# Hyperbolic attention head pipeline: squares redistributed over Pool, DVE and ACT, lags changed, DVE step reordered, output hand-off shifted

A Trainium2 kernel in raw Bass, reviewed for correctness before it was run.

## The reference

~~~python
import numpy as np
import jax
import jax.numpy as jnp
def _softmax(x, axis=-1):
    return jax.nn.softmax(x, axis=axis)
def _gelu(x):
    return jax.nn.gelu(x, approximate=True)
def _silu(x):
    return jax.nn.silu(x)
def _sigmoid(x):
    return jax.nn.sigmoid(x)
def _layernorm(x, axis=-1, eps=1e-05):
    m = jnp.mean(x, axis=axis, keepdims=True)
    v = jnp.var(x, axis=axis, keepdims=True)
    return (x - m) / jnp.sqrt(v + eps)
def _scatter_add(tgt, idx, src, axis=0):
    return tgt.at[idx].add(src)
def _segment_sum(src, seg, n):
    return jax.ops.segment_sum(src, seg, n)
kernel_name = 'mk_hybrid_d1_jaxref_r4_df23ad'
def setup_inputs(seed: int=0):
    np.random.seed(seed)
    _w = jnp.asarray
    def _L0_attn_a_setup():
        import jax, jax.numpy as jnp
        import numpy as np
        B, N, D, H, DH = (2, 512, 256, 16, 64)
        key = jax.random.key(seed)
        ks = jax.random.split(key, 5)
        x = jax.random.normal(ks[0], (B, N, D), dtype=jnp.float32)
        Wq = jax.random.normal(ks[1], (D, H * DH), dtype=jnp.float32) * 0.02
        Wk = jax.random.normal(ks[2], (D, H * DH), dtype=jnp.float32) * 0.02
        Wv = jax.random.normal(ks[3], (D, H * DH), dtype=jnp.float32) * 0.02
        Wo = jax.random.normal(ks[4], (H * DH, D), dtype=jnp.float32) * 0.02
        bo = jnp.zeros((D,), dtype=jnp.float32)
        return {'x': x, 'Wq': Wq, 'Wk': Wk, 'Wv': Wv, 'Wo': Wo, 'bo': bo}
    _L0_attn_a_in = _L0_attn_a_setup()
    def _L0_attn_b_setup():
        import jax, jax.numpy as jnp
        import numpy as np
        EPS = 1e-05
        def exp_map_at_origin(v, c):
            sqrt_c = jnp.sqrt(c)
            v_norm = jnp.maximum(jnp.linalg.norm(v, axis=-1, keepdims=True), EPS)
            return 1.0 / sqrt_c * jnp.tanh(sqrt_c * v_norm) * (v / v_norm)
        def log_map_at_origin(y, c):
            sqrt_c = jnp.sqrt(c)
            y_norm = jnp.maximum(jnp.linalg.norm(y, axis=-1, keepdims=True), EPS)
            y_norm_clamped = jnp.minimum(y_norm, 1.0 / sqrt_c - EPS)
            return 1.0 / sqrt_c * jnp.arctanh(sqrt_c * y_norm_clamped) * (y / y_norm)
        def poincare_distance(x, y, c):
            sqrt_c = jnp.sqrt(c)
            xns = jnp.sum(x * x, axis=-1, keepdims=True)
            yns = jnp.sum(y * y, axis=-1, keepdims=True)
            xy = jnp.einsum('bhsd,bhtd->bhst', x, y)
            xnsb = xns
            ynsb = jnp.swapaxes(yns, -2, -1)
            diff_norm_sq = xnsb - 2.0 * xy + ynsb
            denom = jnp.maximum((1.0 - c * xnsb) * (1.0 - c * ynsb), EPS)
            arg = jnp.maximum(1.0 + 2.0 * c * diff_norm_sq / denom, 1.0 + EPS)
            return 1.0 / sqrt_c * jnp.arccosh(arg)
        key = jax.random.key(seed)
        ks = jax.random.split(key, 5)
        B, S, D = (2, 256, 256)
        x = jax.random.normal(ks[0], (B, S, D), dtype=jnp.float32)
        scale = 0.02
        W_q = scale * jax.random.normal(ks[1], (D, D), dtype=jnp.float32)
        W_k = scale * jax.random.normal(ks[2], (D, D), dtype=jnp.float32)
        W_v = scale * jax.random.normal(ks[3], (D, D), dtype=jnp.float32)
        W_o = scale * jax.random.normal(ks[4], (D, D), dtype=jnp.float32)
        return {'x': x, 'W_q': W_q, 'W_k': W_k, 'W_v': W_v, 'W_o': W_o, 'log_c': jnp.zeros((), jnp.float32), 'beta': jnp.zeros((), jnp.float32), 'attention_bias': jnp.zeros((), jnp.float32)}
    _L0_attn_b_in = _L0_attn_b_setup()
    def _L0_ffn_setup():
        import jax, jax.numpy as jnp
        import numpy as np
        B, S, D, O, E, R = (8, 512, 256, 256, 8, 4)
        TOP_K = 2
        SCALING = 4.0 / 4.0
        key = jax.random.key(seed)
        k0, k1, k2, k3, k4 = jax.random.split(key, 5)
        hidden_states = jax.random.normal(k0, (B, S, D), dtype=jnp.float32)
        W_lin = jax.random.normal(k1, (O, D), dtype=jnp.float32) * 0.02
        b_lin = jnp.zeros((O,), dtype=jnp.float32)
        gate_w = jax.random.normal(k2, (E, D), dtype=jnp.float32) * 0.02
        left = jax.random.normal(k3, (E, D, R), dtype=jnp.float32) * 0.02
        right = jax.random.normal(k4, (E, R, O), dtype=jnp.float32) * 0.02
        return {'hidden_states': hidden_states, 'W_lin': W_lin, 'b_lin': b_lin, 'gate_w': gate_w, 'left': left, 'right': right}
    _L0_ffn_in = _L0_ffn_setup()
    _d = {'L0_attn_a_x': _L0_attn_a_in['x'], 'L0_attn_a_Wq': _L0_attn_a_in['Wq'], 'L0_attn_a_Wk': _L0_attn_a_in['Wk'], 'L0_attn_a_Wv': _L0_attn_a_in['Wv'], 'L0_attn_a_Wo': _L0_attn_a_in['Wo'], 'L0_attn_a_bo': _L0_attn_a_in['bo'], 'L0_attn_b_W_q': _L0_attn_b_in['W_q'], 'L0_attn_b_W_k': _L0_attn_b_in['W_k'], 'L0_attn_b_W_v': _L0_attn_b_in['W_v'], 'L0_attn_b_W_o': _L0_attn_b_in['W_o'], 'L0_attn_b_log_c': _L0_attn_b_in['log_c'], 'L0_attn_b_beta': _L0_attn_b_in['beta'], 'L0_attn_b_attention_bias': _L0_attn_b_in['attention_bias'], 'L0_ffn_W_lin': _L0_ffn_in['W_lin'], 'L0_ffn_b_lin': _L0_ffn_in['b_lin'], 'L0_ffn_gate_w': _L0_ffn_in['gate_w'], 'L0_ffn_left': _L0_ffn_in['left'], 'L0_ffn_right': _L0_ffn_in['right']}
    _x0 = _d['L0_attn_a_x']
    _d['L0_attn_a_x'] = jax.random.normal(jax.random.fold_in(jax.random.key(seed), 1), (2, 2048, 256), dtype=_x0.dtype)
    del _x0
    return _d
def reference(L0_attn_a_x, L0_attn_a_Wq, L0_attn_a_Wk, L0_attn_a_Wv, L0_attn_a_Wo, L0_attn_a_bo, L0_attn_b_W_q, L0_attn_b_W_k, L0_attn_b_W_v, L0_attn_b_W_o, L0_attn_b_log_c, L0_attn_b_beta, L0_attn_b_attention_bias, L0_ffn_W_lin, L0_ffn_b_lin, L0_ffn_gate_w, L0_ffn_left, L0_ffn_right):
    def _L0_attn_a_ref(x, Wq, Wk, Wv, Wo, bo):
        import jax, jax.numpy as jnp
        import numpy as np
        B, N, D, H, DH = (2, 512, 256, 16, 64)
        b, n, _ = x.shape
        scale = DH ** (-0.5)
        q = (x @ Wq).reshape(b, n, H, DH)
        k = (x @ Wk).reshape(b, n, H, DH)
        v = (x @ Wv).reshape(b, n, H, DH)
        base = (2.0 ** 8) ** (1.0 / H)
        slope = 1.0 / base ** jnp.arange(1, H + 1, dtype=jnp.float32)
        pos = jnp.arange(n, dtype=jnp.float32)
        bias = slope[:, None, None] * (pos[:, None] - pos[None, :])
        scores = jnp.einsum('bihd,bjhd->bhij', q, k) * scale + bias[None]
        causal = pos[:, None] >= pos[None, :]
        scores = jnp.where(causal[None, None], scores, jnp.float32(-1e+30))
        attn = jax.nn.softmax(scores, axis=-1)
        out = jnp.einsum('bhij,bjhd->bihd', attn, v).reshape(b, n, H * DH)
        return out @ Wo + bo
    def _L0_attn_b_ref(x, W_q, W_k, W_v, W_o, log_c, beta, attention_bias):
        import jax, jax.numpy as jnp
        import numpy as np
        EPS = 1e-05
        def exp_map_at_origin(v, c):
            sqrt_c = jnp.sqrt(c)
            v_norm = jnp.maximum(jnp.linalg.norm(v, axis=-1, keepdims=True), EPS)
            return 1.0 / sqrt_c * jnp.tanh(sqrt_c * v_norm) * (v / v_norm)
        def log_map_at_origin(y, c):
            sqrt_c = jnp.sqrt(c)
            y_norm = jnp.maximum(jnp.linalg.norm(y, axis=-1, keepdims=True), EPS)
            y_norm_clamped = jnp.minimum(y_norm, 1.0 / sqrt_c - EPS)
            return 1.0 / sqrt_c * jnp.arctanh(sqrt_c * y_norm_clamped) * (y / y_norm)
        def poincare_distance(x, y, c):
            sqrt_c = jnp.sqrt(c)
            xns = jnp.sum(x * x, axis=-1, keepdims=True)
            yns = jnp.sum(y * y, axis=-1, keepdims=True)
            xy = jnp.einsum('bhsd,bhtd->bhst', x, y)
            xnsb = xns
            ynsb = jnp.swapaxes(yns, -2, -1)
            diff_norm_sq = xnsb - 2.0 * xy + ynsb
            denom = jnp.maximum((1.0 - c * xnsb) * (1.0 - c * ynsb), EPS)
            arg = jnp.maximum(1.0 + 2.0 * c * diff_norm_sq / denom, 1.0 + EPS)
            return 1.0 / sqrt_c * jnp.arccosh(arg)
        B, S, D = x.shape
        H = 16
        dh = D // H
        c = jax.nn.softplus(log_c)
        beta_pos = jax.nn.softplus(beta)
        def split_heads(t):
            return jnp.transpose(t.reshape(B, S, H, dh), (0, 2, 1, 3))
        q_t = split_heads(x @ W_q.T)
        k_t = split_heads(x @ W_k.T)
        v_t = split_heads(x @ W_v.T)
        q_h = exp_map_at_origin(q_t, c)
        k_h = exp_map_at_origin(k_t, c)
        v_h = exp_map_at_origin(v_t, c)
        dist = poincare_distance(q_h, k_h, c)
        scores = -beta_pos * dist - attention_bias
        weights = jax.nn.softmax(scores, axis=-1)
        v_tan = log_map_at_origin(v_h, c)
        out_tan = jnp.einsum('bhst,bhtd->bhsd', weights, v_tan)
        out_hyp = exp_map_at_origin(out_tan, c)
        out_heads_tan = log_map_at_origin(out_hyp, c)
        concat = jnp.transpose(out_heads_tan, (0, 2, 1, 3)).reshape(B, S, D)
        return concat @ W_o.T
    def _L0_ffn_ref(hidden_states, W_lin, b_lin, gate_w, left, right):
        import jax, jax.numpy as jnp
        import numpy as np
        B, S, D, O, E, R = (8, 512, 256, 256, 8, 4)
        TOP_K = 2
        SCALING = 4.0 / 4.0
        bsz, seq, d_in = hidden_states.shape
        x = hidden_states.reshape(-1, d_in)
        logits = x @ gate_w.T
        scores = jax.nn.softmax(logits, axis=-1)
        weights, idx = jax.lax.top_k(scores, TOP_K)
        base = x @ W_lin.T + b_lin
        left_sel = left[idx]
        right_sel = right[idx]
        t = jnp.einsum('nd,nkdr->nkr', x, left_sel)
        out_k = jnp.einsum('nkr,nkro->nko', t, right_sel)
        lora = jnp.sum(weights[..., None] * out_k, axis=1) * SCALING
        return (base + lora).reshape(bsz, seq, -1)
    x = L0_attn_a_x
    x = x + _L0_attn_a_ref(_layernorm(x, axis=-1), L0_attn_a_Wq, L0_attn_a_Wk, L0_attn_a_Wv, L0_attn_a_Wo, L0_attn_a_bo)
    x = x + _L0_ffn_ref(_layernorm(x, axis=-1), L0_ffn_W_lin, L0_ffn_b_lin, L0_ffn_gate_w, L0_ffn_left, L0_ffn_right)
    x = x + _L0_attn_b_ref(_layernorm(x, axis=-1), L0_attn_b_W_q, L0_attn_b_W_k, L0_attn_b_W_v, L0_attn_b_W_o, L0_attn_b_log_c, L0_attn_b_beta, L0_attn_b_attention_bias)
    x = x + _L0_ffn_ref(_layernorm(x, axis=-1), L0_ffn_W_lin, L0_ffn_b_lin, L0_ffn_gate_w, L0_ffn_left, L0_ffn_right)
    return x
_drawn_inputs = setup_inputs
def setup_inputs(seed=0):
    import zlib
    import numpy as np
    out = dict(_drawn_inputs(seed))
    spreads = {'L0_attn_a_bo': (0.0, 0.1), 'L0_ffn_b_lin': (0.0, 0.1)}
    factors = {'L0_attn_a_Wq': 8.0,
     'L0_attn_a_Wk': 8.0,
     'L0_attn_b_W_q': 8.0,
     'L0_attn_b_W_k': 8.0,
     'L0_attn_b_W_v': 4.828,
     'L0_attn_b_W_o': 4.472,
     'L0_ffn_gate_w': 8.0,
     'L0_ffn_left': 8.0,
     'L0_ffn_right': 8.0}
    for name, (base, spread) in spreads.items():
        noise = np.random.default_rng([zlib.crc32(name.encode()), seed]).standard_normal(out[name].shape)
        drawn = base * np.exp(spread * noise) if base else spread * noise
        out[name] = jnp.asarray(drawn.astype(out[name].dtype))
    for name, factor in factors.items():
        out[name] = (out[name] * factor).astype(out[name].dtype)
    return out
~~~

## The kernel before

This version passed the check below.

Parts that the change does not touch are left out, as marked.

~~~python
from contextlib import ExitStack
import concourse.bass as bass
from concourse import mybir
F32 = mybir.dt.float32
F32R = mybir.dt.float32r
BF16 = mybir.dt.bfloat16
U32 = mybir.dt.uint32
ALU = mybir.AluOpType
ACT = mybir.ActivationFunctionType
AX = mybir.AxisListType
P = 128
BATCH, SEQ, D = 2, 2048, 256
TB = SEQ // P
NT = BATCH * TB
KC = D // P
LN_EPS = 1e-5
BANK = 512
class Env:
    pass
def make_env(nc, ctx):
    e = Env()
    e.ctx = ctx
    e.X = ctx.enter_context(nc.sbuf_tensor("X", [P, NT, D], F32))
    e.ident = ctx.enter_context(nc.sbuf_tensor("ident", [P, P], F32))
    e.ident_bf = ctx.enter_context(nc.sbuf_tensor("ident_bf", [P, P], BF16))
    e.mean = ctx.enter_context(nc.sbuf_tensor("ln_mean", [P, NT], F32))
    e.rstd = ctx.enter_context(nc.sbuf_tensor("ln_rstd", [P, NT], F32))
    e.ln_eps = ctx.enter_context(nc.sbuf_tensor("ln_eps", [P, 1], F32))
    e.psum = ctx.enter_context(nc.psum_tensor("psum", [P, 8 * BANK], F32))
    return e
def stage_load(nc, env, x):
    with ExitStack() as ctx:
        x_loaded = env.ctx.enter_context(nc.semaphore("x_loaded"))
        consts = env.ctx.enter_context(nc.semaphore("consts"))
# ... lines 35 to 52 left out
def stage_ln_stats(nc, env, name):
    with ExitStack() as ctx:
        stats = ctx.enter_context(nc.sbuf_tensor(f"{name}_stats", [P, NT, 6], F32))
        tmp = ctx.enter_context(nc.sbuf_tensor(f"{name}_tmp", [P, 4, NT], F32))
        stats_done = env.ctx.enter_context(nc.semaphore(f"{name}_stats_done"))
        step = env.ctx.enter_context(nc.semaphore(f"{name}_step"))
        var_done = env.ctx.enter_context(nc.semaphore(f"{name}_var_done"))
        std_done = env.ctx.enter_context(nc.semaphore(f"{name}_std_done"))
# ... lines 61 to 86 left out
E, R = 8, 4
NB_OUT = D + E + E * R
def stage_ffn(nc, env, name, w_cat, right_aug, out=None):
    RA = E * R + 1
    with ExitStack() as ctx:
        def sb(n, shape, dt=F32):
            return ctx.enter_context(nc.sbuf_tensor(f"{name}_{n}", shape, dt))
        def sem(n):
            return env.ctx.enter_context(nc.semaphore(f"{name}_{n}"))
# ... lines 96 to 126 left out
        def _(sp):
            sp.dma_start(wc[:, :, :], w_cat.rearrange("(c p) n -> p c n", p=P)).then_inc(w_loaded, 16)
            sp.dma_start(ra[:, :], right_aug).then_inc(w_loaded, 16)
            if out is not None:
                ov = out.rearrange("(t p) d -> p t d", p=P)
                for q in range(8):
# ... lines 133 to 143 left out
        def _(dve):
            n_chain = [0]
            def link(ins, per_iter, i, k):
                ins.then_inc(chain, 1)
                dve.wait_ge(chain, i * per_iter + k)
                dve.sem_inc(passed, 1)
            def normalize(t, j, first=False):
                if not first:
                    dve.wait_ge(xT_done, t - 1)
                nc.vector.tensor_scalar(xn[:, j, :], tile_of_X(t), env.mean[:, bass.ds(t, 1)],
                                        env.rstd[:, bass.ds(t, 1)], ALU.subtract, ALU.mult).then_inc(xn_done, 1)
            STEPS = 7
# ... lines 156 to 253 left out
HA, DH = 16, 64
PAIRS = HA // 2
IB = 256
NIB = SEQ // IB
SCALE = DH ** -0.5
NEG = -1e30
def stage_attn_a(nc, env, wqk, wv, wo, bo, slopes):
    UNITS = 2 * TB
# ... lines 262 to 268 left out
    NCH, NEV = chunk0[UNITS], evac0[UNITS]
    LAG = 2
    ROWS = 3
    NV, NQK = 4, 16
    NPROJ = NV + NQK
# ... lines 274 to 280 left out
    STEPS = UNITS + LAG + 4
    with ExitStack() as ctx:
        def sb(n, shape, dt=F32):
            return ctx.enter_context(nc.sbuf_tensor(f"a_{n}", shape, dt))
        def sem(n):
            return env.ctx.enter_context(nc.semaphore(f"a_{n}"))
# ... lines 287 to 325 left out
        def evacuate(eng, copy, u, g, dve_side):
            h, it = u % 2, u // 2
            il = it % 2
            for i, (a, z) in enumerate(evacs[u]):
# ... lines 330 to 332 left out
                eng.wait_ge(probT_done, g * NEV + e + 1)
                if it % 2 == 0 and i == 0 or (it % 2 == 0 and count(on_dve, e) == count(on_dve, evac0[u]) and dve_side):
                    if it >= 2:
                        eng.wait_ge(av_done, g * NIB + it // 2)
# ... lines 337 to 490 left out
        def _(pe):
            pe.wait_ge(mask_done, 2)
            with pe.Fori(0, BATCH) as b:
# ... lines 494 to 503 left out
                with pe.Fori(0, PAIRS) as hp:
# ... lines 505 to 527 left out
                    def scores(u):
                        it, h = u // 2, u % 2
                        rows = slice(it * P, (it + 1) * P)
                        for i, (a, z) in enumerate(chunks[u]):
# ... lines 532 to 534 left out
                            for s0 in range(a, z, BANK):
# ... lines 536 to 539 left out
                                last = nc.tensor.matmul(o, q_st[:, h, rows], k_lo[:, h, s0:s1], start=False,
                                                        stop=not last_one)
                                if last_one:
                                    last = nc.tensor.matmul(o[:, s1 - s0 - P:s1 - s0], env.ident_bf[:, :], mask[:, :],
# ... lines 544 to 553 left out
                                else:
                                    pe.wait_ge(act_evac, g * n_act + p + 1 - count(on_dve, p + 1))
                            else:
                                pe.wait_ge(dve_evac, g * n_dve)
                                pe.wait_ge(act_evac, g * n_act)
                            for jt in range(a, z):
                                last = nc.tensor.transpose(bank(4 + e % 2, (jt - a) * P, (jt - a + 1) * P),
                                                           srow[:, u % ROWS, jt * P:(jt + 1) * P], env.ident[:, :])
                            last.then_inc(probT_done, 1)
                    def product_with_v(ib):
                        e = evac0[4 * (ib + 1)]
                        pe.wait_ge(zrep_done, g * TB + 2 * (ib + 1))
                        if ib >= 2:
                            pe.wait_ge(x_added, b * TB + TB + g * NIB + ib - 1)
                        else:
                            pe.wait_ge(x_added, b * TB + TB + g * NIB)
                        for i in range(2):
                            last = nc.tensor.matmul(bank(6 + ib % 2, IB + i * P, IB + (i + 1) * P),
                                                    zrep[:, (2 * ib + i) % 4, :, :].rearrange("p h d -> p (h d)"),
                                                    env.ident[:, :], start=(i == 0), stop=True, skip_group_check=True)
                        last.then_inc(zT_done, 1)
                        pe.wait_ge(dve_evac, g * n_dve + count(on_dve, e))
                        pe.wait_ge(act_evac, g * n_act + e - count(on_dve, e))
                        for jt in range(2 * ib + 2):
                            lo = P if jt == 2 * ib + 1 else 0
                            for h in range(2):
                                last = nc.tensor.matmul(bank(6 + ib % 2, lo, IB)[h * DH:(h + 1) * DH, :],
                                                        v_sb[:, jt, h * DH:(h + 1) * DH], pT[:, h, jt, lo:IB],
                                                        start=(jt == 0), stop=(jt == 2 * ib + 1), skip_group_check=True)
                        last.then_inc(av_done, 1)
                    def out_projection(ib):
                        if ib == 0:
                            pe.wait_ge(wo_loaded, (g + 1) * 16)
                        pe.wait_ge(oT_done, g * NIB + ib + 1)
                        for i in range(2):
                            last = nc.tensor.matmul(bank(6 + ib % 2, i * IB, (i + 1) * IB),
                                                    oT[:, ib % 2, i * P:(i + 1) * P], wo_sb[:, :], start=True, stop=True,
                                                    skip_group_check=True)
                        last.then_inc(op_done, 1)
                    for s in range(STEPS):
                        if s < UNITS:
                            scores(s)
                        for ib in range(NIB):
                            if av_step[ib] == s:
                                product_with_v(ib)
                            if op_step[ib] == s:
                                out_projection(ib)
                        if 0 <= s - LAG < UNITS:
                            transposes(s - LAG)
HB, DB = 16, 16
GUARD = 1e-5
FLOOR = 1e-12
AUG = DB + 2
SPLITS = 7
Q_PARTS, K_PARTS = "hmlhmhl", "hmlmhlh"
KST = SPLITS * AUG
COLS = SEQ
NCHK = TB
HALF = COLS // 2
A_RING, Y_RING = 4, 8
BATCHED = 4
SQUARES = "PDAAPDAAPDDAPDAA"
AV_LAG = Y_RING + 1
D_LAG = 4
MAX_DIST = 14.4
def stage_attn_b(nc, env, w_qkv, w_o, scalars, ra_scratch, x_scratch):
    with ExitStack() as ctx:
        def sb(n, shape, dt=F32):
            return ctx.enter_context(nc.sbuf_tensor(f"b_{n}", shape, dt))
        def sem(n):
            return env.ctx.enter_context(nc.semaphore(f"b_{n}"))
        tok = sb("tok", [P, 3, TB, D])
        y_ring = sb("y_ring", [P, Y_RING // 2, COLS])
        x_ring = env.X[:, :, :].rearrange("p t d -> p (t d)").rearrange("p (s n) -> p s n", n=COLS)
        a_ring = sb("a_ring", [P, A_RING, COLS])
        xnT = y_ring[:, 0:KC, :]
        xn = y_ring[:, 2, :].rearrange("p (j d) -> p j d", d=D)[:, 0:4, :]
        w_in = y_ring[:, 3, 0:KC * 3 * D].rearrange("p (c n) -> p c n", c=KC)
        sq = a_ring[:, 0, 0:2 * 3 * D].rearrange("p (j n) -> p j n", j=2)
        osq = y_ring[:, 0:2, :].rearrange("p a n -> p (a n)")
        oT = y_ring[:, 2, 0:2 * D].rearrange("p (j n) -> p j n", j=2)
        wo_sb = y_ring[:, 3, 0:KC * D].rearrange("p (c n) -> p c n", c=KC)
        ra_rep = sb("ra_rep", [P, 2, SEQ])
        qT = sb("qT", [KST, 2, SEQ], BF16)
        kT = sb("kT", [KST, 2, SEQ], BF16)
        v_aug = sb("v_aug", [P, 2, TB, 32])
        cap = sb("cap", [P, 2, TB])
        aug = sb("aug", [P, 2, TB, AUG])
        stack = sb("stack", [P, 2, TB, SPLITS, AUG], BF16)
        arr = sb("arr", [P, 4, TB * HB])
        o_sb = sb("o_sb", [P, BANK])
        zinv = sb("zinv", [P, TB])
        sc = sb("sc", [P, 24])
        NS_Q, E_K, EN_K, CAP_K = range(4)
        tmp = a_ring[:, 0, :].rearrange("p (i n) -> p i n", n=TB * HB)
        nsq = a_ring[:, 1, 0:3 * TB * HB].rearrange("p (i n) -> p i n", n=TB * HB)
        ons = a_ring[:, 2, 0:3 * TB * HB].rearrange("p (i n) -> p i n", n=TB * HB)
        raT = a_ring[:, 3, 0:2 * P].rearrange("p (c k) -> p c k", c=2)
        names = ("scal_loaded scal chain w_loaded wo_loaded zeroed xn_done xT_done xT_copied proj_done tok_copied "
                 "sq_done nsq_done root_all x_all th_all ra_done raT_done raT_copied ra_stored ra_loaded0 ra_loaded1 factors_done "
                 "pool_step stack_done grpT_done grp_copied "
                 "x_saved x_back v_ready scores_done scores_read a_ready sq_A sq_D sq_P root_done sum_done ln_done w_done av_done "
                 "o_copied oT_done o_done osq_done osum_done oroot_done o_scaled loT_done loT_copied out_done "
                 "x_added gz_done arr_freed passed").split()
        S = {n: sem(n) for n in names}
        block = ctx.enter_context(nc.Block())
        def bank(i, a=0, b=BANK):
            return env.psum[:, i * BANK + a:i * BANK + b]
        def half_ps(j):
            return env.psum[:, j * 2 * BANK:(j + 1) * 2 * BANK]
        (LOGC, BETA, C, SC, NEG_S, SHIFT, XMAX, ONE, MINUS1, C2, NEG_C) = range(11)
        def col(i, n=1):
            return sc[:, i:i + n]
        def slot(ring, k):
            return k % ring
        def y_slot(k):
            s = k % Y_RING
            return y_ring[:, s, :] if s < Y_RING // 2 else x_ring[:, s - Y_RING // 2, :]
        def av(n):
            return n + Y_RING
        def summed(n):
            return n + A_RING
        def squared(g, k):
            return g * SQUARES.count(SQUARES[k]) + SQUARES[:k].count(SQUARES[k])
        def square_by(eng, engine, name, g, k):
            if SQUARES[k] != name:
                return
            eng.wait_ge(S["a_ready"], g * NCHK + k + 1)
            eng.wait_ge(S["av_done"], g * NCHK + k + 1)
            a = a_ring[:, slot(A_RING, k), :]
            engine.tensor_tensor(y_slot(k), a, a, ALU.mult).then_inc(S["sq_" + name], 1)
        @block.sync
        def _(sp):
            sp.dma_start(sc[:, LOGC:BETA + 1], scalars.to_broadcast([P, 2])).then_inc(S["scal_loaded"], 16)
            with sp.Fori(0, BATCH) as b:
# ... lines 689 to 698 left out
                def load_ra(h, j):
                    g = b * HB + h
                    if not (isinstance(h, int) and h < 2):
                        sp.wait_ge(S["scores_read"], (g - 1) * 2 * NCHK)
                    else:
                        sp.wait_ge(S["scores_read"], b * HB * 2 * NCHK)
                    src = ra_scratch[bass.ds(b, 1)].rearrange("a (t h) k -> (a h) t k", h=HB)[bass.ds(h, 1)]
                    sp.dma_start(ra_rep[:, j, :].rearrange("p (t k) -> p t k", k=P), src.to_broadcast([P, TB, P])
# ... lines 707 to 721 left out
        def _(pool):
# ... lines 723 to 727 left out
            PREP = 20
            def prep(b, h, j, squares=False):
                g = b * HB + h
                todo = [k for k in range(NCHK) if SQUARES[k] == "P"] if squares else []
                early = [k for k in todo if k < NCHK // 2 - 1]
                every = PREP // (len(early) + 1)
                n = [0]
                def step(ins):
                    n[0] += 1
                    ins.then_inc(S["pool_step"], 1)
                    if todo and todo[0] in early and n[0] % every == 0:
                        square_by(pool, nc.gpsimd, "P", g - 1, todo.pop(0))
                def sync():
                    pool.wait_ge(S["pool_step"], g * PREP + n[0])
# ... lines 742 to 744 left out
                def toks(i):
                    return tok[:, i, :, :].rearrange("p t (h d) -> p t h d", d=DB)[:, :, bass.ds(h, 1), :].rearrange(
                        "p t a d -> p t (a d)")
                if not (isinstance(h, int) and h < 2):
                    pool.wait_ge(S["scores_read"], (g - 1) * 2 * NCHK)
                    pool.sem_inc(S["passed"], 1)
                step(nc.gpsimd.tensor_copy(cap[:, j, :].unsqueeze(2), of(CAP_K)))
# ... lines 752 to 774 left out
                while todo:
                    square_by(pool, nc.gpsimd, "P", g - 1, todo.pop(0))
                if not (isinstance(h, int) and h < 2):
                    pool.wait_ge(S["av_done"], av((g - 1) * NCHK))
                    pool.sem_inc(S["passed"], 1)
                nc.gpsimd.tensor_copy(v_aug[:, j, :, 0:DB], toks(2)).then_inc(S["v_ready"], 1)
            with pool.Fori(0, BATCH) as b:
# ... lines 782 to 790 left out
                for k in range(NCHK):
                    square_by(pool, nc.gpsimd, "P", b * HB + HB - 1, k)
        @block.vector
        def _(dve):
# ... lines 795 to 799 left out
            T = 11
            dve.sem_inc(S["sum_done"], A_RING)
            dve.wait_ge(S["scal_loaded"], 16)
            link(nc.vector.memset(col(ONE), 1.0))
# ... lines 804 to 834 left out
            FACTORS = 24
# ... lines 836 to 842 left out
            with dve.Fori(0, BATCH) as b:
# ... lines 844 to 869 left out
                chained(nc.vector.reciprocal(tmp[:, 7, :], x2[:, 1, :]))
                nc.vector.reciprocal(ons[:, 2, :], x2[:, 0, :]).then_inc(S["ra_done"], 1)
                chained(nc.vector.tensor_scalar(arr[:, E_K, :], tmp[:, 7, :], col(C2), None, ALU.mult))
                nc.vector.tensor_tensor(arr[:, EN_K, :], n2[:, 1, :], arr[:, E_K, :], ALU.mult)
                chained(nc.vector.tensor_tensor(f2[:, 1, :], f2[:, 1, :], arr[:, E_K, :], ALU.mult))
                chained(nc.vector.tensor_scalar(f2[:, 1, :], f2[:, 1, :], -2.0, None, ALU.mult))
                chained(nc.vector.reciprocal(tmp[:, 2, :], tmp[:, 2, :]))
                chained(nc.vector.tensor_scalar(tmp[:, 2, :], tmp[:, 2, :], col(XMAX), 1.0, ALU.mult, ALU.min))
                for i, f in enumerate((3, 4, 2)):
                    dst = tok[:, i, :, :].rearrange("p t n -> p (t n)").rearrange("p (n d) -> p n d", d=DB)
                    chained(nc.vector.tensor_tensor(dst, dst, tmp[:, f, :].unsqueeze(2).to_broadcast([P, TB * HB, DB]),
                                                    ALU.mult))
                dve.sem_inc(S["factors_done"], 1)
                def root_sum(g, k):
                    n = g * NCHK + k
                    dve.wait_ge(S["root_done"], n + 1)
                    kk = k % NCHK
                    y = y_slot(kk)
                    nc.vector.tensor_tensor(y, a_ring[:, slot(A_RING, kk), :], y, ALU.add).then_inc(S["sum_done"], 1)
                def argument(g, k, j):
                    a = a_ring[:, slot(A_RING, k), :]
                    dve.wait_ge(S["sum_done"], g * NCHK + k + 1)
                    for s in range(2):
                        dve.wait_ge(S["scores_done"], g * 2 * NCHK + 2 * k + s + 1)
                        nc.vector.scalar_tensor_tensor(out=a[:, s * HALF:(s + 1) * HALF],
                                                       in0=ra_rep[:, j, s * HALF:(s + 1) * HALF], scalar=cap[:, j, k:k + 1],
                                                       in1=half_ps(s), op0=ALU.min, op1=ALU.mult).then_inc(S["scores_read"], 1)
                def clamp(g, k):
                    a = a_ring[:, slot(A_RING, k), :]
                    dve.wait_ge(S["scores_read"], g * 2 * NCHK + 2 * k + 2)
                    nc.vector.tensor_scalar(a, a, 1.0, 1.0 + GUARD, ALU.add, ALU.max).then_inc(S["a_ready"], 1)
                def group_copied(g, i, j):
                    dve.wait_ge(S["grpT_done"], g * 4 + i + 1)
                    dst = (qT, kT)[i // 2][:, j, (i % 2) * 1024:(i % 2 + 1) * 1024]
                    nc.vector.tensor_copy(dst, bank(6 + (i + 1) % 2).bitcast(BF16)[0:KST, :]).then_inc(S["grp_copied"], 1)
                def out_copy(g):
                    dve.wait_ge(S["av_done"], av((g + 1) * NCHK))
                    dve.wait_ge(S["oT_done"], g)
                    nc.vector.tensor_copy(o_sb[:, :], out_bank(g_par)).then_inc(S["o_copied"], 1)
                def out_scale(g, h):
                    dve.wait_ge(S["oT_done"], g + 1)
                    o = bank(6).rearrange("p (c i d) -> p i c d", c=4, i=4)
                    z = zinv[:, :].rearrange("p (i c) -> p i c", c=4)
                    nc.vector.reciprocal(z.unsqueeze(3), o[:, :, :, DB:DB + 1]).then_inc(S["arr_freed"], 1)
                    dve.wait_ge(S["arr_freed"], g + 1)
                    for i in range(4):
                        dst = t3(tok[:, 0, 4 * i:4 * i + 4, :])[:, :, bass.ds(h, 1), :].rearrange("p t a d -> p t (a d)")
                        last = nc.vector.tensor_tensor(dst, o[:, i, :, 0:DB],
                                                       z[:, i, :].unsqueeze(2).to_broadcast([P, 4, DB]), ALU.mult)
                        last.then_inc(S["o_done"], 1)
                def out_bank(par):
                    return bank(4 + par)
                for i in range(4):
                    group_copied(b * HB, i, 0)
                dve.wait_ge(S["grp_copied"], b * HB * 4 + 4)
                def head(h, j, first, last):
                    nonlocal g_par
                    g = b * HB + h
                    dve.wait_ge(S[f"ra_loaded{j}"], (g - j) * 8 + 16)
                    dve.wait_ge(S["pool_step"], g * 20 + 20)
                    for k in range(NCHK):
                        if k >= D_LAG or not first:
                            root_sum(g, k - D_LAG)
                        argument(g, k, j)
                        clamp(g, k)
                        if k % BATCHED == BATCHED - 1:
                            for m in range(k + 1 - BATCHED, k + 1):
                                square_by(dve, nc.vector, "D", g, m)
                        if not first and k == 9:
                            g_par = 1 - j
                            out_copy(g - 1)
                        if not first and k == 11:
                            out_scale(g - 1, h - 1)
                        if not last and 12 <= k < 16:
                            group_copied(g + 1, k - 12, 1 - j)
                g_par = 0
                dve.wait_ge(S["x_saved"], (b + 1) * 64)
                head(0, 0, True, False)
                with dve.Fori(0, HB // 2 - 1) as i:
                    head(i * 2 + 1, 1, False, False)
                    head(i * 2 + 2, 0, False, False)
                head(HB - 1, 1, False, True)
                g = b * HB + HB
                for k in range(NCHK - D_LAG, NCHK):
                    root_sum(g, k - NCHK)
                g_par = 1
                out_copy(g - 1)
                out_scale(g - 1, HB - 1)
                dve.wait_ge(S["o_done"], g * 4)
                o_all = tok[:, 0, :, :].rearrange("p t n -> p (t n)")
                dve.wait_ge(S["av_done"], av(g * NCHK))
                nc.vector.tensor_tensor(osq, o_all, o_all, ALU.mult).then_inc(S["osq_done"], 1)
                dve.wait_ge(S["osq_done"], b + 1)
                nc.vector.reduce_sum(ons[:, 0, :], osq.rearrange("p (n d) -> p n d", d=DB), AX.X).then_inc(S["osum_done"], 1)
                dve.wait_ge(S["oroot_done"], b + 1)
                chained(nc.vector.tensor_scalar(ons[:, 1, :], ons[:, 1, :], col(SC), 1e-30, ALU.mult, ALU.max))
                chained(nc.vector.reciprocal(ons[:, 0, :], ons[:, 1, :]))
                chained(nc.vector.tensor_scalar(ons[:, 1, :], ons[:, 0, :], col(XMAX), 1.0, ALU.mult, ALU.min))
                o3 = o_all.rearrange("p (n d) -> p n d", d=DB)
                nc.vector.tensor_tensor(o3, o3, ons[:, 1, :].unsqueeze(2).to_broadcast([P, TB * HB, DB]), ALU.mult
                                        ).then_inc(S["o_scaled"], 1)
                for t in range(TB):
                    dve.wait_ge(S["out_done"], b * TB + t + 1)
                    dve.wait_ge(S["x_back"], (b + 1) * 64)
                    xt = env.X[:, bass.ds(b * TB + t, 1), :].rearrange("p a d -> p (a d)")
                    nc.vector.tensor_tensor(xt, bank(2 + t % 2, 0, D), xt, ALU.add).then_inc(S["x_added"], 1)
                while base[1] < FACTORS:
                    chained(nc.vector.tensor_copy(col(T + 10), col(ONE)))
                assert base[1] == FACTORS, base[1]
                dve.wait_ge(S["x_added"], (b + 1) * TB)
        @block.scalar
        def _(act):
            act.wait_ge(S["gz_done"], 1)
            T = 11
            nc.scalar.activation(col(T + 2, 2), col(T, 2), ACT.Exp).then_inc(S["scal"], 1)
            act.wait_ge(S["scal"], 1)
            nc.scalar.activation(col(T + 4, 2), col(T + 2, 2), ACT.Ln, bias=col(ONE)).then_inc(S["scal"], 1)
            act.wait_ge(S["gz_done"], 2)
            nc.scalar.activation(col(SC), col(C), ACT.Sqrt).then_inc(S["scal"], 1)
            act.wait_ge(S["gz_done"], 3)
            nc.scalar.activation(col(T + 9), col(T + 7), ACT.Ln).then_inc(S["scal"], 1)
            with act.Fori(0, BATCH) as b:
                act.wait_ge(S["x_added"], b * TB)
                for q in range(TB // 4):
                    act.wait_ge(S["xT_done"], b * TB + 4 * q + 4)
                    for c in range(KC):
                        nc.scalar.activation(xnT[:, c, q * BANK:(q + 1) * BANK], bank(4 + c), ACT.Copy
                                             ).then_inc(S["xT_copied"], 1)
                for t in range(TB):
                    act.wait_ge(S["proj_done"], b * TB + t + 1)
                    ps = half_ps(t % 2)[:, 0:3 * D]
                    if t >= 2:
                        act.wait_ge(S["nsq_done"], b * TB + t - 1)
# ... lines 1003 to 1012 left out
                def square(g, k):
                    if SQUARES[k] != "A":
                        return
                    act.wait_ge(S["a_ready"], g * NCHK + k + 1)
                    act.wait_ge(S["av_done"], g * NCHK + k + 1)
                    nc.scalar.activation(y_slot(k), a_ring[:, slot(A_RING, k), :], ACT.Square).then_inc(S["sq_A"], 1)
                def root(g, k):
                    act.wait_ge(S["sq_" + SQUARES[k]], squared(g, k) + 1)
                    nc.scalar.activation(y_slot(k), y_slot(k), ACT.Sqrt, bias=col(MINUS1)).then_inc(S["root_done"], 1)
                def log(g, k):
                    act.wait_ge(S["sum_done"], summed(g * NCHK + k + 1))
                    nc.scalar.activation(y_slot(k), y_slot(k), ACT.Ln).then_inc(S["ln_done"], 1)
                def weight(g, k):
                    act.wait_ge(S["ln_done"], g * NCHK + k + 1)
                    nc.scalar.activation(y_slot(k), y_slot(k), ACT.Exp, bias=col(SHIFT), scale=col(NEG_S)
                                         ).then_inc(S["w_done"], 1)
                def batch(first, second, g, n):
                    ks = range(n * BATCHED, (n + 1) * BATCHED)
                    for k in ks:
                        first(g, k)
                        if k > ks[0]:
                            second(g, k - 1)
# ... lines 1035 to 1040 left out
                NB = NCHK // BATCHED
# ... lines 1042 to 1060 left out
        def _(pe):
            pe.sem_inc(S["av_done"], Y_RING)
            with pe.Fori(0, BATCH) as b:
                for t in range(TB):
# ... lines 1065 to 1080 left out
                    last.then_inc(S["proj_done"], 1)
                pe.wait_ge(S["ra_done"], b + 1)
                for c in range(2):
                    last = nc.tensor.transpose(bank(6, c * P, (c + 1) * P), ons[:, 2, c * P:(c + 1) * P], env.ident[:, :])
                last.then_inc(S["raT_done"], 1)
                pe.wait_ge(S["tok_copied"], (b + 1) * TB)
                pe.wait_ge(S["raT_copied"], b + 1)
                def group(g, i, j):
                    if i == 0:
                        pe.wait_ge(S["stack_done"], g + 1)
                    pe.wait_ge(S["grp_copied"], g * 4 + max(i - 1, 0))
                    ps = bank(6 + (i + 1) % 2).bitcast(BF16)
                    for t in range(8):
                        src = stack[:, i // 2, (i % 2) * 8 + t, :, :].rearrange("p s d -> p (s d)")
                        last = nc.tensor.transpose(ps[0:KST, t * P:(t + 1) * P], src, env.ident_bf[:, :])
                    last.then_inc(S["grpT_done"], 1)
                def scores(g, k, j, first):
                    for s in range(2):
                        n = g * 2 * NCHK + 2 * k + s
                        if first and k == 0:
                            pe.wait_ge(S["scores_read"], g * 2 * NCHK)
                        elif k > 0:
                            pe.wait_ge(S["scores_read"], n - 1)
                        else:
                            pe.wait_ge(S["scores_read"], g * 2 * NCHK - (1 - s))
                        for i in range(2):
                            cs = slice(s * HALF + i * BANK, s * HALF + (i + 1) * BANK)
                            last = nc.tensor.matmul(half_ps(s)[:, i * BANK:(i + 1) * BANK], kT[:, j, k * P:(k + 1) * P],
                                                    qT[:, j, cs], start=True, stop=True)
                        last.then_inc(S["scores_done"], 1)
                def product(g, k, j):
                    pe.wait_ge(S["w_done"], g * NCHK + k + 1)
                    if k == 0:
                        pe.wait_ge(S["v_ready"], g + 1)
                        pe.wait_ge(S["o_copied"], g_before(g))
                    for i in range(4):
                        last = nc.tensor.matmul(bank(4 + j)[32 * i:32 * i + 32, :], v_aug[:, j, k, :],
                                                y_slot(k)[:, i * BANK:(i + 1) * BANK],
                                                start=(k == 0), stop=(k == NCHK - 1), skip_group_check=True)
                    last.then_inc(S["av_done"], 1)
                def g_before(g):
                    return g_first[0] if g_first[0] is not None else g - 1
                g_first = [None]
                def out_transposes(g):
                    pe.wait_ge(S["o_copied"], g + 1)
                    for c in range(4):
                        last = nc.tensor.transpose(bank(6, c * P, (c + 1) * P), o_sb[:, c * P:(c + 1) * P], env.ident[:, :])
                    last.then_inc(S["oT_done"], 1)
                for i in range(4):
                    group(b * HB, i, 0)
                pe.wait_ge(S["grp_copied"], b * HB * 4 + 4)
                def head(h, j, first, last):
                    g = b * HB + h
                    for k in range(NCHK):
                        scores(g, k, j, first)
                        if k >= AV_LAG:
                            g_first[0] = b * HB if first else None
                            product(g, k - AV_LAG, j)
                            g_first[0] = None
                        elif not first:
                            product(g - 1, k + NCHK - AV_LAG, 1 - j)
                        if not first and k == 10:
                            out_transposes(g - 1)
                        if not last and 12 <= k < 16:
                            if k == 12:
                                pe.wait_ge(S["o_done"], g * 4)
                                pe.wait_ge(S["scores_read"], g * 2 * NCHK)
                            group(g + 1, k - 12, 1 - j)
                    if not last:
                        pe.wait_ge(S["grp_copied"], (g + 2) * 4)
                        pe.sem_inc(S["passed"], 1)
                head(0, 0, True, False)
                with pe.Fori(0, HB // 2 - 1) as i:
                    head(i * 2 + 1, 1, False, False)
                    head(i * 2 + 2, 0, False, False)
                head(HB - 1, 1, False, True)
                g = b * HB + HB
                for k in range(NCHK - AV_LAG, NCHK):
                    product(g - 1, k, 1)
                out_transposes(g - 1)
                pe.wait_ge(S["o_scaled"], b + 1)
                pe.wait_ge(S["wo_loaded"], (b + 1) * 16)
                for t in range(TB):
                    if t >= 2:
                        pe.wait_ge(S["loT_copied"], b * TB + t - 1)
                    for c in range(KC):
                        last = nc.tensor.transpose(bank(t % 2, c * P, (c + 1) * P), tok[:, 0, t, c * P:(c + 1) * P],
                                                   env.ident[:, :])
                    last.then_inc(S["loT_done"], 1)
                    pe.wait_ge(S["loT_copied"], b * TB + t + 1)
                    if t >= 2:
                        pe.wait_ge(S["x_added"], b * TB + t - 1)
                    for c in range(KC):
                        last = nc.tensor.matmul(bank(2 + t % 2, 0, D), oT[:, t % 2, c * P:(c + 1) * P], wo_sb[:, c, :],
                                                start=(c == 0), stop=(c == KC - 1))
                    last.then_inc(S["out_done"], 1)
                pe.wait_ge(S["x_added"], (b + 1) * TB)
def program(nc, x, wqk, wv, wo, bo, slopes, w_cat, right_aug, w_qkv, w_o, scalars, out):
    ra_scratch = nc.dram_tensor("ra_scratch", (BATCH, TB * HB, P), F32).ap()
    x_scratch = nc.dram_tensor("x_scratch", (BATCH * SEQ, D), F32).ap()
    with ExitStack() as ctx:
        env = make_env(nc, ctx)
        stage_load(nc, env, x)
        stage_ln_stats(nc, env, "ln0")
        stage_attn_a(nc, env, wqk, wv, wo, bo, slopes)
        stage_ln_stats(nc, env, "ln1")
        stage_ffn(nc, env, "ffn0", w_cat, right_aug)
        stage_ln_stats(nc, env, "ln2")
        stage_attn_b(nc, env, w_qkv, w_o, scalars, ra_scratch, x_scratch)
        stage_ln_stats(nc, env, "ln3")
        stage_ffn(nc, env, "ffn1", w_cat, right_aug, out=out)
def kernel(**inputs):
    import numpy as np
    import concourse.bacc as _bacc
    from concourse.bass_utils import run_bass_kernel_spmd as _run
    i = {k[3:]: np.asarray(v) for k, v in inputs.items()}
    wqk = np.stack([i[n].reshape(KC, P, HA, DH).transpose(2, 1, 0, 3) for n in ("attn_a_Wq", "attn_a_Wk")], 2)
    base = np.float32((2.0 ** 8) ** (1.0 / HA))
    slopes = (np.float32(1.0) / base ** np.arange(1, HA + 1, dtype=np.float32)).reshape(1, HA)
    arrays = {
        "x": i["attn_a_x"].reshape(BATCH * SEQ, D),
        "wqk": wqk,
        "wv": i["attn_a_Wv"].reshape(KC, P, PAIRS, 2 * DH).transpose(2, 1, 0, 3),
        "wo": i["attn_a_Wo"].reshape(PAIRS, 2 * DH, D),
        "bo": i["attn_a_bo"].reshape(1, D),
        "slopes": slopes,
        "w_cat": np.concatenate([i["ffn_W_lin"].T, i["ffn_gate_w"].T, i["ffn_left"].transpose(1, 0, 2).reshape(D, E * R)], 1),
        "right_aug": np.concatenate([i["ffn_right"].reshape(E * R, D), i["ffn_b_lin"].reshape(1, D)], 0),
# ... lines 1209 to 1214 left out
    for name, a in arrays.items():
        a = np.ascontiguousarray(a)
        fed[f"in_{name}_dram"] = a
        args[name] = nc.dram_tensor(f"in_{name}_dram", a.shape, F32, kind="ExternalInput").ap()
    args["out"] = nc.dram_tensor("out_0_dram", (BATCH * SEQ, D), F32, kind="ExternalOutput").ap()
# ... lines 1220 to 1223 left out
~~~

## The change

The change rebalances the per-head pipeline of `stage_attn_b`. Two more of the sixteen squares go to Pool and one leaves DVE, and PE trails the scores by ten chunks instead of nine. On DVE, the batched squares and the score evacuation come first in each step, and `root_sum` runs three chunks behind, between `argument` and `clamp`. Copy, transpose and scaling of the previous head's output move one step later to match. The PE wait on `o_done` moves to the first group that writes bank 6, and a wait that the score waits before it imply is dropped.

~~~diff
--- before.py
+++ after.py
@@ -611,11 +611,11 @@
 NCHK = TB
 HALF = COLS // 2
 A_RING, Y_RING = 4, 8
 BATCHED = 4
-SQUARES = "PDAAPDAAPDDAPDAA"
-AV_LAG = Y_RING + 1
-D_LAG = 4
+SQUARES = "PDAAPDPAPDAAPDPA"
+AV_LAG = Y_RING + 2
+D_LAG = A_RING - 1
 MAX_DIST = 14.4
 def stage_attn_b(nc, env, w_qkv, w_o, scalars, ra_scratch, x_scratch):
     with ExitStack() as ctx:
         def sb(n, shape, dt=F32):
@@ -927,19 +927,19 @@
                     g = b * HB + h
                     dve.wait_ge(S[f"ra_loaded{j}"], (g - j) * 8 + 16)
                     dve.wait_ge(S["pool_step"], g * 20 + 20)
                     for k in range(NCHK):
+                        if k % BATCHED == BATCHED - 1:
+                            for m in range(k + 1 - BATCHED, k):
+                                square_by(dve, nc.vector, "D", g, m)
+                        argument(g, k, j)
                         if k >= D_LAG or not first:
                             root_sum(g, k - D_LAG)
-                        argument(g, k, j)
                         clamp(g, k)
-                        if k % BATCHED == BATCHED - 1:
-                            for m in range(k + 1 - BATCHED, k + 1):
-                                square_by(dve, nc.vector, "D", g, m)
-                        if not first and k == 9:
+                        if not first and k == 10:
                             g_par = 1 - j
                             out_copy(g - 1)
-                        if not first and k == 11:
+                        if not first and k == 12:
                             out_scale(g - 1, h - 1)
                         if not last and 12 <= k < 16:
                             group_copied(g + 1, k - 12, 1 - j)
                 g_par = 0
@@ -1138,14 +1138,13 @@
                             product(g, k - AV_LAG, j)
                             g_first[0] = None
                         elif not first:
                             product(g - 1, k + NCHK - AV_LAG, 1 - j)
-                        if not first and k == 10:
+                        if not first and k == 11:
                             out_transposes(g - 1)
                         if not last and 12 <= k < 16:
-                            if k == 12:
+                            if k == 13:
                                 pe.wait_ge(S["o_done"], g * 4)
-                                pe.wait_ge(S["scores_read"], g * 2 * NCHK)
                             group(g + 1, k - 12, 1 - j)
                     if not last:
                         pe.wait_ge(S["grp_copied"], (g + 2) * 4)
                         pe.sem_inc(S["passed"], 1)
~~~

## The check

The check is the build for the chip, then a run in the instruction-level simulator with its race detector on. The run must end, and the outputs must be finite and agree with the reference within bounds. The ways it can end:

A. it passes
B. a data race: two accesses to the same memory (SBUF, PSUM or DRAM) that nothing orders, a PSUM bank conflict among them
C. a semaphore race: a wait that different increments can meet, or an increment or clear that is not ordered with a wait and can change what the wait sees
D. deadlock or hang: instructions wait on each other for ever, whether the build finds the cycle, the simulator stops, or the run times out
E. NaN or inf turns up in an output or on the way
F. wrong values: finite, but they differ from the reference by more than the check allows
G. a read of memory that was never written or still holds another tile's data, or an access out of bounds
H. the build refuses the kernel: no space, an operand or instruction that the hardware rules do not allow, or a check of the builder such as low-precision accumulation
I. the chip stops the program with an error

## The review, before the run

**Square assignment.** `"PDAAPDPAPDAAPDPA"` has 16 letters: P at 0,4,6,8,12,14; D at 1,5,9,13; A at 2,3,7,10,11,15. The new DVE loop `range(k + 1 - BATCHED, k)` leaves out m = k, but no D sits at an index equal to 3 mod 4, so no square is lost. `squared()` derives its counts from the string (6, 4 and 6 per head). Each engine goes in ascending order, so `root` waits on the right increment.

**Pool prep.** `early` becomes 0,4,6 and `every` = 20//4 = 5, so squares follow steps 5, 10 and 15. At step 20 the next entry is 8, which is not early. The step count stays 20. Square 6 needs the previous head's product 14, at PE step 8. That comes well before PE waits on `stack_done` at step 12.

**a_ring (4 slots).** `argument(k)` overwrites chunk k-4. Its wait `sum_done >= g*16+k+1`, with 4 pre-added, requires `root_sum(k-4)`, which now runs in DVE step k-1. `root_sum(k-3)` uses another slot than `argument(k)`. The square's read is covered through `sq_*` to `root_done` to `sum_done`. The tail runs `root_sum` for 13..15, so every chunk is summed once.

**y ring (8 slots).** Square m waits for product m-8, which PE now issues at step m+2, after `scores(m+2)`. Those scores need `argument(m+1)`. This is the tight place:
- D square 4n+1 runs at the head of DVE step 4n+3, when arguments through 4n+2 are issued. PE can reach step 4n+3.
- ACT square 4n+3 needs PE step 4n+5, hence `argument(4n+4)`, hence `root_sum(4n)` and `root(4n)`. `batch` issues that root before the square.
- `root_sum(4n+2)` in DVE step 4n+5 waits behind that ACT square, which needs only `argument(4n+4)`.
- Across heads, square 15 needs product 7 at PE step 1 of the next head, hence `argument(g+1,0)`. That needs only `root_sum(12)`, done in step 15.
- At the end of a head PE waits for `grp_copied`. DVE step 15 needs square 13, so product 5, which PE issued before that wait.

No cycle appears whether ACT runs log/weight right after each square/root batch or one batch later.

**Products.** With `AV_LAG` 10, a head does its own 0..5. The next head's steps 0..9, or the PE tail, do 6..15. All are issued once. Banks 4/5 stay guarded by `o_copied`.

**Output hand-off.** The last product of head g-1 is at PE step 9, `out_copy` at DVE step 10, transposes at PE step 11, and `out_scale` at DVE step 12. Each waits only on an earlier step.

**Banks 6 and 7.** `group` i=0 writes bank `6 + (i + 1) % 2` = 7, while `out_scale` reads bank 6. i=1 is the first to write bank 6, and it is issued at k=13 directly after `wait_ge(S["o_done"], g * 4)`. `o_done` rises four times per head, so g*4 covers head g-1. Reuse of bank 7 is guarded by `grp_copied`.

**Removed wait.** `scores_read >= g*32` at k=12 is implied by `scores(g,12,s)`, which waits for g*32+23+s. DVE's overwrite of the other half of `qT`/`kT` follows its own `scores_done` waits for head g-1.

**X overlay.** Pool's squares 6 and 14 write slots inside `env.X`. They follow `a_ready`, which follows DVE's `x_saved` wait.

**Numerics.** The same square is only moved between engines, though ACT computes it with its `Square` activation and Pool and DVE with a product. Shapes, dtypes and initialisation are unchanged.

Least trust goes to the three-way loop among ACT's batch order, PE's ten-chunk lag and DVE's three-chunk lag at head boundaries, because the ACT head loop is not shown.

Chances: A 0.86, B 0.04, C 0.01, D 0.06, E 0.005, F 0.01, G 0.005, H 0.005, I 0.005.

Forecast: A

## The result

The version passed the check.

## An earlier try

An earlier version of this change deadlocked:

~~~text
DeadlockException: Deadlock detected!
simulate(): machine quiescent with 10 timeline(s) still parked — deadlock:
  core 0 I-3864: parked on SemWait { wait: SyncWait { sync_type: semaphore, id: 192, ant_name: Some("b_a_ready"), wait_mode: sem_ge_reg, wait_value: None, wait_reg: Some("Pool_tmp_3861") }, receive_overhead_ns: 8 }
  core 0 I-4804: parked on SemWait { wait: SyncWait { sync_type: semaphore, id: 200, ant_name: Some("b_av_done"), wait_mode: sem_ge_reg, wait_value: None, wait_reg: Some("DVE_tmp_4784") }, receive_overhead_ns: 7 }
  core 0 I-4806: parked on DeviceAcquire { device: Engine { engine: DVE, component: WAIT_STAGE }, role: OTHER, parts: DeviceParts { mask: 65535, mode: 0 } }
  core 0 I-6233: parked on SemWait { wait: SyncWait { sync_type: semaphore, id: 192, ant_name: Some("b_a_ready"), wait_mode: sem_ge_reg, wait_value: None, wait_reg: Some("Activation_tmp_6230") }, receive_overhead_ns: 4 }
  core 0 I-6995: parked on DeviceAcquire { device: Engine { engine: PE, component: WAIT_STAGE }, role: OTHER, parts: DeviceParts { mask: 65535, mode: 0 } }
[cut]
~~~

From that version to this one:

~~~diff
--- before.py
+++ after.py
@@ -606,19 +606,19 @@
 AUG = DB + 2
 SPLITS = 7
 Q_PARTS, K_PARTS = "hmlhmhl", "hmlmhlh"
 KST = SPLITS * AUG
 COLS = SEQ
 NCHK = TB
 HALF = COLS // 2
 A_RING, Y_RING = 4, 8
 BATCHED = 4
-SQUARES = "PDAAPDAAPDDAPDAA"
+SQUARES = "PDAAPDPAPDAAPDPA"
 AV_LAG = Y_RING + 2
 D_LAG = A_RING - 1
 MAX_DIST = 14.4
 def stage_attn_b(nc, env, w_qkv, w_o, scalars, ra_scratch, x_scratch):
     with ExitStack() as ctx:
         def sb(n, shape, dt=F32):
             return ctx.enter_context(nc.sbuf_tensor(f"b_{n}", shape, dt))
         def sem(n):
             return env.ctx.enter_context(nc.semaphore(f"b_{n}"))
~~~

## Which parts matter

Each of these was run through the same check:

- the change without its part at lines 615 to 617 (from `SQUARES = "PDAAPDAAPDDAPDAA"`) of the kernel before: deadlocked ("DeadlockException: Deadlock detected! / simulate(): machine quiescent with 10 timeline(s) still parked — deadlock: /   core 0 I-3837: parked on SemWait { wait: SyncWait { sync_type: semaphore, id: 192, ant_name: Some("b_a_ready"), wait_mode: sem_ge_reg, wait_value: None, wait_reg: Some("Pool_tmp_3834") }, receive_overhead_ns: 8 }")
- the change without its part at lines 931 to 941 (from `if k >= D_LAG or not first:`) of the kernel before: passed the check
- the change without its part at lines 1142 to 1147 (from `if not first and k == 10:`) of the kernel before: passed the check

## Why

The change holds because two waits stay clear of the instructions that satisfy them. The runs, read with the code, show that both margins are thin.

**DVE squares against PE products.** A DVE square m waits for `av_done >= g*16 + m + 1`. Y_RING = 8 is added at the start, so this means product m-8. With `AV_LAG = Y_RING + 2`, PE issues that product at step m+2, after `scores(g, k, j, first)` of the same step. Those scores wait on `pe.wait_ge(S["scores_read"], n - 1)`, which needs both halves of `argument(m+1)`.

The new DVE order puts the batched squares ahead of `argument(g, k, j)` in step 4n+3, so only arguments through 4n+2 have been issued. The rule is therefore m+1 <= 4n+2. The new string has D at 1, 5, 9 and 13, and all four satisfy it.

The earlier try differed only in `SQUARES`, whose D at 10 breaks the rule:
- In DVE step 11, square 10 stands before `argument(11)` and waits for product 2.
- In PE step 12, product 2 stands after `scores(12)`, which waits for `argument(11)`.

In the first head, `scores_read` stops at 22 while PE needs 23 for the first half. `av_done` cannot reach the 11 that DVE needs. The dump agrees: DVE is parked on `b_av_done`, and Pool and ACT on `b_a_ready`, which `clamp(11)` (for ACT) and `clamp(12)` (for Pool) behind the stuck square would have raised.

**The argument ring.** `argument(k)` waits on `sum_done >= g*16 + k + 1`, with 4 added at the start, so it needs `root_sum(k-4)`. In the new order `root_sum(g, k - D_LAG)` follows `argument` in the same step. With `D_LAG = A_RING - 1`, `root_sum(k-4)` was issued one step earlier.

With D_LAG 4 it would be issued just after the wait that needs it. At k = 4 of the first head, DVE would wait for `sum_done` 5, with 4 counted and the fifth increment later in its own stream. The run without lines 615 to 617 restores D_LAG 4 and deadlocked. That run also restored the string and the product lag. By the code, D at 10 is harmless there, because product 2 then comes at PE step 11 and needs only `argument(10)`.

**The DVE reorder.** The run without lines 931 to 941 passed. With squares after `argument` and `clamp`, and `root_sum` before `argument`, the new constants still satisfy both rules. The reorder is not needed to pass the check. By the code, it is what rules out D_LAG 4 and, with AV_LAG 10, a D at 2, 6 or 10.

**The output hand-off.** The last product of head g-1 is at PE step 9. Copy at DVE step 10, transposes at PE step 11 and scaling at DVE step 12 each need only earlier work. `group` i=0 writes bank 7. i=1 is the first to write bank 6, directly after `pe.wait_ge(S["o_done"], g * 4)` at k = 13, and `o_done` rises four times per head. Moving that wait to k = 14 would let the transposes overwrite bank 6 under `out_scale` (not run).

The removed `scores_read` wait is implied by `scores(g,12,s)`, which already needs at least g*32+23. The run without lines 1142 to 1147 kept that wait and PE's earlier steps, and also passed.

**Not settled.** No run changes D_LAG or AV_LAG alone. The ACT head loop is left out, so its freedom from a cycle rests on the passing run. No timing is shown, so whether the change is faster is unknown.

## On a chip

The pass says nothing about speed on the chip: the Trainium skill's page "SBUF — State Buffer" says a DVE instruction with two SBUF inputs contends with a GpSimd instruction that reads SBUF, and this change gives Pool two more squares that read `a_ring`. The accuracy of the ACT `Sqrt`, `Ln` and `Exp` steps on hardware is also open, since no chip run is shown, though the change does not touch them.

## The review in hindsight

The forecast was right. The deciding step was "D square 4n+1 runs at the head of DVE step 4n+3, when arguments through 4n+2 are issued." It sets PE's need for `argument(m+1)` against what DVE has already issued, which is exactly the condition the earlier try broke with D at 10. The other deciding line was that `argument(k)` requires `root_sum(k-4)`, "which now runs in DVE step k-1". The run without lines 615 to 617 breaks that one.

There is one real gap. For the DVE squares, the review ruled out indices equal to 3 mod 4, to show that no square is lost, and then worked out only m = 4n+1. It did not say that m = 4n+2 would close a cycle between DVE and PE, so the reason square 10 had to leave DVE is missing. It also put the least trust in head boundaries, while the recorded deadlocks are explained inside a head. The order of the ACT loop is not printed, so caution there was fair.

## What to carry to other kernels

When a change moves a wait earlier inside an in-order engine's loop body, recompute for that wait which increment it needs and whether that increment, or anything it depends on, now stands later in the same engine's stream. Lags, ring depths and tables that assign work to engines form one constraint: here the new order and lags deadlocked with the old assignment string and passed with the new one. Check every index the table gives to the moved engine, and work out which neighbouring index would fail. When a reordered ring reuse waits on its own engine's sums, a lag equal to the ring depth can make the engine wait for itself.
